# A change to a kernel

A Trainium2 kernel in raw Bass for eight cores. Each change is traced through the code before it is run; then its result is given, and at the end why.

## The inputs

From the reference program:

~~~python
kernel_name = 'mk_prb_d1_jaxref_1024_7b6613'
~~~

The reference program's inputs, by name, type and shape, before any split over the cores:

~~~text
L0_attn_x: float32 [16, 2048, 1024]
L0_attn_wq: float32 [1024, 1024]
L0_attn_wk: float32 [1024, 1024]
L0_attn_wv: float32 [1024, 1024]
L0_attn_wo: float32 [1024, 1024]
L0_attn_pope_bias: float32 [16, 64]
L0_ffn_cn_w1: float32 [1024, 1024]
L0_ffn_cn_b1: float32 [1024]
L0_ffn_cn_w2: float32 [1024, 512]
L0_ffn_cn_b2: float32 [512]
L0_ffn_cn_w3: float32 [512, 256]
L0_ffn_cn_b3: float32 [256]
L0_ffn_cn_w4: float32 [256, 1]
L0_ffn_cn_b4: float32 [1]
L0_ffn_gc_w1: float32 [1024, 512]
L0_ffn_gc_b1: float32 [512]
L0_ffn_gc_w2: float32 [512, 256]
L0_ffn_gc_b2: float32 [256]
L0_ffn_gc_w3: float32 [256, 1]
L0_ffn_gc_b3: float32 [1]
L0_ffn_adaptive_range: float32 [1]
~~~

## The kernel

This version passes the check below. Parts that the changes do not touch are left out, as marked.

~~~python
import numpy as np
import ml_dtypes
import concourse.bass as bass
import concourse.mybir as mybir
from concourse.bass_utils import run_bass_kernel_spmd
F32 = mybir.dt.float32
BF16 = mybir.dt.bfloat16
AF = mybir.ActivationFunctionType
ALU = mybir.AluOpType
AX = mybir.AxisListType
PI = float(np.pi)
S, BATCH, DM, NH = 2048, 2, 1024, 16
D = DM // NH
CK = DM // 128
NP = NH // 2
TB = S // 128
SQC = 1024
QT = 512
NCH = S // QT
C_B1, C_B2, C_B3, C_GB1, C_GB2, C_B4, C_GB3, C_AR, C_POPE, N_SM = 0, 8, 12, 14, 18, 20, 21, 22, 23, 31
class Order:
    def __init__(self):
        self.stages = []
        self.uses = {}
        self.counts = {}
        self.index = {}
        self.place = {}
        self.w = 0
    def add(self, kind, *key, bank=None):
        self.counts[kind] = self.counts.get(kind, 0) + 1
        self.index[(kind,) + key] = self.counts[kind]
        if bank:
            self.uses[bank] = self.uses.get(bank, 0) + 1
            self.place[(kind,) + key] = (bank, self.uses[bank])
        self.stages.append((kind, key))
    def wbank(self):
        self.w += 1
        return f"w{self.w % 2}"
    def nth(self, kind, *key):
        return self.index[(kind,) + key]
    def at(self, kind, *key):
        return self.place[(kind,) + key]
def order_of_work():
    o = Order()
    def qk_unit(s, j, w, ch):
        got = [("qk", s, j, w, ch, c) for c in range(CK)]
        got.append(("qexp", s, j, w, ch))
        got.append(("ln1p", s, j, w, ch))
        if ch % 2:
            got.append(("rope", s, j, w, ch // 2))
        return got
    def v_unit(s, half, tb):
        return [("v", s, half, tb, c) for c in range(CK)] + [("vev", s, half, tb)]
    def put(st):
        first = st[0] in ("qk", "v") and st[-1] == 0
        o.add(*st, bank=o.wbank() if first else None)
    def pv(s, n, later, now):
        j, i = n // 64, n % 64
        key = (s, j, i // 32, i // 16 % 2, i % 16)
        if i % 16 == 0:
            o.add("pvstart", *key[:4], bank="pv0")
            o.uses["pv1"] = o.uses.get("pv1", 0) + 1
        o.add("pv", *key)
        if i % 16 == 15:
            o.add("evac", *key[:4])
            for r in range(4):
                later.append((now + 2 + 2 * r, ("rcp",) + key[:4] + (r,)))
            later.append((now + 10, ("nmul",) + key[:4]))
    def attention(s):
# ... lines 70 to 144 left out
                pos += 1
        for n in (NP * 64 - 2, NP * 64 - 1):
            pv(s, n, later, NP * 64)
        for _, st in later:
            o.add(*st)
    def lnorm(s, tb):
        o.add("lnorm", s, tb)
        o.add("lntr", s, tb, bank=f"s{tb % 2}")
    for s in range(BATCH):
        o.add("ld_wv", s, 0)
        o.add("ld_wqk", s, 0)
        if s:
            o.add("ld_wqk", s, 1)
        o.add("vones", s)
        if s == 0:
            for tb in range(6):
                o.add("ldx0", tb, bank=f"l{tb % 6}")
            o.add("stat", 0, 0)
            o.add("stat", 0, 1)
            lnorm(0, 0)
            units = [(w, ch) for ch in range(NCH) for w in (1, 0)]
            late = []
            for t in range(TB):
                if t + 6 < TB:
                    o.add("ldx0", t + 6, bank=f"l{t % 6}")
                if t == 6:
                    o.add("ld_tabs", s)
                if t + 1 < TB:
                    lnorm(0, t + 1)
                if t == 9:
                    o.add("trig")
                    for r in range(4):
                        o.add("ktab", s, 0, r)
                if t >= 1:
                    for st in v_unit(s, 0, t - 1)[:-1]:
                        put(st)
                if t >= 2:
                    o.add("vev", s, 0, t - 2)
                if t + 2 < TB:
                    o.add("stat", 0, t + 2)
                if t in (10, 11, 12, 13):
                    w, half = t % 2, (t - 10) // 2
                    if half == 0:
                        for ch in range(2):
                            for st in qk_unit(s, 0, w, ch):
                                if st[0] == "rope":
                                    late.append(st)
                                else:
                                    put(st)
                if t in (12, 14):
                    o.add(*late.pop(0))
            for st in v_unit(s, 0, TB - 1)[:-1]:
                put(st)
            o.add("vev", s, 0, TB - 2)
            o.add("vev", s, 0, TB - 1)
            for w in (1, 0):
                for ch in (2, 3):
                    for st in qk_unit(s, 0, w, ch):
                        put(st)
            o.add("ld_wqk", s, 1)
            o.add("ld_small")
        else:
            o.add("ld_tabs", s)
            for r in range(4):
                o.add("ktab", s, 0, r)
            late = []
            for u in range(8):
                for st in qk_unit(s, 0, 1 - u // 4, u % 4):
                    if st[0] == "rope":
                        late.append(st)
                    else:
                        put(st)
                if u >= 2:
                    for st in v_unit(s, 0, u - 2):
                        put(st)
                if u % 2 == 0 and late:
                    o.add(*late.pop())
            for tb in range(6, TB):
                for st in v_unit(s, 0, tb):
                    put(st)
                if tb == 6:
                    o.add(*late.pop())
        attention(s)
        for b in range(2):
            o.add("ldx", s, b, bank=f"x{b}")
        if s == 0:
            o.add("ldu", 0, 1, bank="u0")
        o.add("negw", s)
        def unit(kind, q, ob):
            o.add(kind, s, q, ob, bank=o.wbank())
        due, ready = [], [0, 1]
        def flush(first=True):
            while due and ("fin1", s, due[0]) in o.index:
                tb = due.pop(0)
# ... lines 239 to 242 left out
            for tb in list(ready):
                if first and ("f4t", s, tb // 4, 2) in o.index:
                    ready.remove(tb)
                    o.add("fin1", s, tb)
                    if tb + 2 < TB:
                        o.add("ldx", s, tb + 2, bank=f"x{tb % 2}")
        def fill(units):
            for kind, *key in units:
                if kind == "wo":
                    tb, h = key
                    while h == 0 and tb - 2 in due:
                        flush()
                    o.add("wo", s, tb, h, bank=f"s{tb % 2}" if h == 0 else None)
                    if h:
                        due.append(tb)
                else:
                    unit(kind, *key)
        def norm(tb):
            if s == 0:
                o.add("lnorm", 1, tb)
                if tb + 1 < TB:
                    o.add("ldu", tb + 1, 1, bank="u0")
        def norm_out(tb):
            if s == 0:
                o.add("lntr", 1, tb, bank=f"s{tb % 2}")
        def wo(tb):
            return [("wo", tb, 0), ("wo", tb, 1)]
        def vu(kind, q, lo=0, hi=CK):
            return [(kind, q, ob) for ob in range(lo, hi)]
# ... lines 272 to 278 left out
            def take(n):
                got, pool[:] = pool[:n], pool[n:]
                return got
# ... lines 282 to 327 left out
        for tb in range(14 if s else 12, TB):
# ... lines 329 to 333 left out
def build_program():
    nc = bass.Bass("TRN2", target_bir_lowering=False)
    def inp(name, shape):
        return nc.dram_tensor(name, shape, F32, kind="ExternalInput").ap()
# ... lines 338 to 345 left out
    out_d = nc.dram_tensor("out", [BATCH, S, DM], F32, kind="ExternalOutput").ap()
# ... lines 347 to 352 left out
    A = nc.alloc_sbuf_tensor
# ... lines 354 to 357 left out
    ang, negb, cosb, sinb, msinb = [A(n, [128, NP], F32) for n in ("ang", "negb", "cosb", "sinb", "msinb")]
# ... lines 359 to 373 left out
    def R(name, region, at, width, dtype):
        return nc.alloc_sbuf_tensor_at(name, [128, width], dtype, offset=base + regions[region] + at)
    K = 1024
    xn = R("xn", "xn", 0, CK * S, BF16)
    ai = [R(f"ai{j}", "ai" if j < 4 else "v0", (j % 4) * 4 * K, S, BF16) for j in range(NP)]
    V = [R("V0", "v0", 0, TB * 768, BF16), R("V1", "v1", 0, TB * 768, BF16)]
# ... lines 380 to 393 left out
    Tc, Ts = R("Tc", "tab", 0, S, BF16), R("Ts", "tab", 4 * K, S, BF16)
    TcK, TsK = R("TcK", "tab", 8 * K, S, BF16), R("TsK", "tab", 12 * K, S, BF16)
    mag = [R(f"mag{i}", "tab", (16 + 2 * i) * K, 1024, BF16) for i in range(2)]
    etmp = R("etmp", "tab", 20 * K, 1024, F32)
# ... lines 398 to 406 left out
    ps_s = [nc.alloc_psum_tensor(f"ps_s{i}", [128, 1024], F32) for i in range(2)]
    ps_pv = [nc.alloc_psum_tensor(f"ps_pv{i}", [128, 512], F32) for i in range(2)]
    ps_w = [nc.alloc_psum_tensor(f"ps_w{i}", [128, 512], F32) for i in range(2)]
    o = order_of_work()
    nth, at = o.nth, o.at
    LAST = TB * 4 * NP
# ... lines 413 to 419 left out
    sem = {n: nc.alloc_semaphore(n) for n in names}
    def pw(bank):
        return ps_w[int(bank[1])]
    def pe_program(pe):
        def free(bank, n):
            if n > 1:
                pe.wait_ge(sem[f"{bank}_free"], n - 1)
        pe.wait_ge(sem["ident_ld"], 16)
        for kind, key in o.stages:
            if kind == "lntr":
                s, tb = key
                bank, n = at(kind, *key)
                pe.wait_ge(sem["lnorm_done"], nth("lnorm", s, tb))
                free(bank, n)
                dst = ps_s[tb % 2].bitcast(BF16)
                for c in range(CK):
                    mm = pe.transpose(dst[:, c * 128:(c + 1) * 128], xnb[tb % 2][:, c * 128:(c + 1) * 128], ident[:])
                mm.then_inc(sem[f"{bank}_full"], 1)
            elif kind == "v":
                s, half, tb, c = key
                bank, n = at("v", s, half, tb, 0)
                if c == 0:
                    if tb == 0:
                        pe.wait_ge(sem["wv_ld"], 16 * nth("ld_wv", s, half))
                    if half == 0:
                        b, k = at("lntr", s, tb)
                        pe.wait_ge(sem[f"{b}_free"], k)
                    free(bank, n)
                mm = pe.matmul(pw(bank)[:], xn[:, c * S + tb * 128:c * S + (tb + 1) * 128], wvt[:, c * 512:(c + 1) * 512],
                               start=(c == 0), stop=(c == CK - 1))
                if c == CK - 1:
                    mm.then_inc(sem[f"{bank}_full"], 1)
            elif kind == "qk":
                s, j, w, ch, c = key
                bank, n = at("qk", s, j, w, ch, 0)
                if c == 0:
                    pe.wait_ge(sem[f"wqk_ld{j % 2}"], 16 * (s * 4 + j // 2 + 1))
                    if j == 0:
                        for tb in (4 * ch + 2, 4 * ch + 3):
                            b, k = at("lntr", s, tb)
                            pe.wait_ge(sem[f"{b}_free"], k)
                    free(bank, n)
                mm = pe.matmul(pw(bank)[:], wqk[j % 2][:, (w * CK + c) * 128:(w * CK + c + 1) * 128],
                               xn[:, c * S + ch * 512:c * S + (ch + 1) * 512], start=(c == 0), stop=(c == CK - 1))
                if c == CK - 1:
                    mm.then_inc(sem[f"{bank}_full"], 1)
            elif kind == "score":
                s, j, hh, sq, blk = key
                n = nth("score", *key)
                if hh == 0 and sq == 0 and blk == 0:
                    pe.wait_ge(sem["rope_done"], max(nth("rope", s, j, w, 1) for w in range(2)))
                    if j == 0:
                        for b in range(2):
                            pe.wait_ge(sem[f"s{b}_free"], s_used[(kind,) + key][b])
                if n > 2:
                    pe.wait_ge(sem["exp_done"], n - 2)
                for m in range(2):
                    q0 = sq * SQC + m * 512
                    mm = pe.matmul(ps_s[blk % 2][:, m * 512:(m + 1) * 512], ke[j % 2][hh][:, blk * 128:(blk + 1) * 128],
                                   qe[j % 2][hh][:, q0:q0 + 512], start=True, stop=True)
                mm.then_inc(sem["score_full"], 1)
            elif kind == "pv":
                s, j, hh, sq, blk = key
                n = nth("pv", *key)
                pe.wait_ge(sem["exp_done"], n)
                if blk == 0 and hh == 0 and sq == 0 and j % 4 == 0:
                    pe.wait_ge(sem["ones_done"], 2 * s + 1 + j // 4)
                if hh == 0 and sq == 0 and j in (0, 4):
                    b, k = v_bank[(s, j // 4, blk)]
                    pe.wait_ge(sem[f"{b}_free"], k)
                _, use = at("pvstart", s, j, hh, sq)
                at_v = blk * 768 + j % 4 * 192 + hh * 64
# ... lines 492 to 502 left out
            elif kind == "gc1":
# ... lines 504 to 509 left out
                for ob in range(4):
                    for k in range(CK):
                        mm = pe.matmul(pw(bank)[:, ob:ob + 1], gw1[:, k * 512 + ob * 128:k * 512 + (ob + 1) * 128], gcv[:, k:k + 1],
                                       start=(k == 0), stop=(k == CK - 1))
                mm.then_inc(sem[f"{bank}_full"], 1)
            elif kind == "gc2":
                (s,) = key
# ... lines 517 to 531 left out
            elif kind in ("u", "vv"):
# ... lines 533 to 537 left out
                for k in range(CK):
# ... lines 539 to 543 left out
                    mm = pe.matmul(pw(bank)[:], lhs, xn[:, k * S + q * QT:k * S + (q + 1) * QT], start=(k == 0), stop=(k == CK - 1))
                mm.then_inc(sem[f"{bank}_full"], 1)
            elif kind == "f2":
                s, q, it, ob = key
# ... lines 548 to 551 left out
                for k in range(CK):
                    if ob == 0 and it and k in (0, 4, 6):
                        pe.wait_ge(sem["mixg_done"], 2 * nth("mix", s, q, it, max(1, k // 2)))
                    if ob == 0 and it == 0 and k in (0, CK - 1):
                        for kk in ((CK - 3, CK - 2) if k == 0 else (k,)):
                            hb, hn = at("u", s, q, kk)
                            pe.wait_ge(sem[f"{hb}_free"], hn)
                    mm = pe.matmul(pw(bank)[:], w2t[:, k * 512 + ob * 128:k * 512 + (ob + 1) * 128], h1[q % 2][:, k * QT:(k + 1) * QT],
                                   start=(k == 0), stop=(k == CK - 1))
                mm.then_inc(sem[f"{bank}_full"], 1)
            elif kind == "f3":
                s, q, it, ob = key
                bank, n = at(kind, *key)
                if ob == 0:
                    for kk in (2, 3):
                        hb, hn = at("f2", s, q, it, kk)
                        pe.wait_ge(sem[f"{hb}_free"], hn)
                free(bank, n)
                for k in range(4):
                    mm = pe.matmul(pw(bank)[:], w3t[:, k * 256 + ob * 128:k * 256 + (ob + 1) * 128], h2[:, k * QT:(k + 1) * QT],
                                   start=(k == 0), stop=(k == 3))
                mm.then_inc(sem[f"{bank}_full"], 1)
            elif kind in ("f4b", "f4t"):
                s, q, it = key
                bank, n = at(kind, *key)
                for kk in range(2):
                    hb, hn = at("f3", s, q, it, kk)
                    pe.wait_ge(sem[f"{hb}_free"], hn)
                free(bank, n)
                if kind == "f4b":
                    for k in range(2):
                        mm = pe.matmul(ps_pv[0][:], w4r[:, k * 128:(k + 1) * 128], h3[:, k * QT:(k + 1) * QT], start=(k == 0), stop=(k == 1))
                else:
                    for b in range(4):
                        for k in range(2):
                            mm = pe.matmul(ps_pv[1][:, b:b + 1], h3[:, k * QT + b * 128:k * QT + (b + 1) * 128], w4r[:, k * 128:k * 128 + 1],
                                           start=(k == 0), stop=(k == 1))
                mm.then_inc(sem[f"{bank}_full"], 1)
            elif kind == "wo":
                s, tb, h = key
# ... lines 592 to 600 left out
                if h:
                    mm.then_inc(sem[f"{bank}_full"], 1)
    s_used, v_bank, pv1_off, gone = {}, {}, {}, {"s0": 0, "s1": 0}
    for kind, key in o.stages:
# ... lines 605 to 613 left out
    def act_program(act):
        act.wait_ge(sem["ang_done"], 2)
        act.activation(sinb[:], ang[:], AF.Sin, bias=epsc[:, 2:3], scale=1.0)
        act.activation(negb[:], ang[:], AF.Abs, bias=epsc[:, 2:3], scale=1.0).then_inc(sem["trig_a"], 1)
        act.wait_ge(sem["trig_a"], 1)
        act.activation(cosb[:], negb[:], AF.Sin, bias=epsc[:, 1:2], scale=-1.0).then_inc(sem["trig_a"], 1)
        n_rln = 0
        for kind, key in o.stages:
            if kind == "stat" and key[0] == 0 or kind == "rstd":
                if kind == "stat":
                    s, tb = key
                    lo, hi, need = tb, tb + 1, nth("stat", s, tb)
                else:
                    lo, hi, need = TB, 2 * TB, nth("stat", 1, TB - 1)
                act.wait_ge(sem["mv_done"], need)
                act.activation(rs[:, lo:hi], mv[:, 2 * lo + 1:2 * hi:2], AF.Ln, bias=epsc[:, 0:1], scale=1.0).then_inc(sem["rln_done"], 1)
                n_rln += 1
                act.wait_ge(sem["rln_done"], n_rln)
                act.activation(rs[:, lo:hi], rs[:, lo:hi], AF.Exp, bias=0.0, scale=-0.5).then_inc(sem["rs_done"], 1)
            elif kind == "lntr":
                s, tb = key
                bank, n = at(kind, *key)
                act.wait_ge(sem[f"{bank}_full"], n)
                src = ps_s[tb % 2].bitcast(BF16)[:, 0:CK * 128].rearrange("p (c t) -> p c t", c=CK)
                dst = xn[:].rearrange("p (c t) -> p c t", c=CK)[:, :, tb * 128:(tb + 1) * 128]
                act.copy(dst, src).then_inc(sem[f"{bank}_free"], 1)
            elif kind == "qexp":
                s, j, w, ch = key
                bank, n = at("qk", s, j, w, ch, 0)
                act.wait_ge(sem[f"{bank}_full"], n)
                if nth(kind, *key) > 2:
                    act.wait_ge(sem["ln1p_done"], nth(kind, *key) - 2)
                act.activation(etmp[:, ch % 2 * 512:ch % 2 * 512 + 512], pw(bank)[:], AF.Exp, bias=0.0, scale=1.0).then_inc(sem[f"{bank}_free"], 1)
            elif kind == "ln1p":
                s, j, w, ch = key
                n = nth(kind, *key)
                bank, k = at("qk", s, j, w, ch, 0)
                act.wait_ge(sem[f"{bank}_free"], k)
                half = (n - 1) // 2 + 1
                if half > 2:
                    act.wait_ge(sem["rope_done"], half - 2)
                act.activation(mag[half % 2][:, ch % 2 * 512:ch % 2 * 512 + 512], etmp[:, ch % 2 * 512:ch % 2 * 512 + 512], AF.Ln, bias=1.0, scale=1.0).then_inc(sem["ln1p_done"], 1)
            elif kind == "score":
                s, j, hh, sq, blk = key
                n = nth("score", *key)
                act.wait_ge(sem["score_full"], n)
                if n > 3:
                    pb, pn = (n - 4) // 16, (n - 4) % 16
                    if pn == 15:
                        act.wait_ge(sem["pv1_full"], pv1_uses[pb])
                    else:
                        act.wait_ge(sem["pv_done"], (n - 3) - (n - 3) // 16)
                act.activation(pt[(n - 1) % 3][:], ps_s[blk % 2][:], AF.Exp, bias=-8.0, scale=0.125).then_inc(sem["exp_done"], 1)
            elif kind == "gca":
                (s,) = key
                b, k = at("gc1", s)
                act.wait_ge(sem[f"{b}_free"], k)
                for ob in range(4):
                    g = act.activation(hg1[:, ob:ob + 1], hgp[:, ob:ob + 1], AF.Gelu, bias=sm[:, C_GB1 + ob:C_GB1 + ob + 1], scale=1.0 / S)
                g.then_inc(sem["hg_done"], 1)
            elif kind == "gcb":
                (s,) = key
                act.wait_ge(sem["pv1_full"], at("gc2", s)[1])
                act.activation(hg2[:, 0:1], ps_pv[1][:, 0:1], AF.Gelu, bias=sm[:, C_GB2:C_GB2 + 1], scale=1.0)
                act.activation(hg2[:, 1:2], ps_pv[1][:, 1:2], AF.Gelu, bias=sm[:, C_GB2 + 1:C_GB2 + 2], scale=1.0).then_inc(sem["pv1_free"], 1)
            elif kind == "gcc":
                (s,) = key
                act.wait_ge(sem["pv1_full"], at("gc3", s)[1])
                if s:
                    act.wait_ge(sem["cA_done"], s)
                act.activation(tgf[:], ps_pv[1][:, 0:1], AF.Tanh, bias=gtmp[:, 0:1], scale=0.5).then_inc(sem["pv1_free"], 1)
            elif kind == "u":
                s, q, ob = key
                bank, n = at(kind, *key)
                act.wait_ge(sem[f"{bank}_full"], n)
                act.activation(h1[q % 2][:, ob * QT:(ob + 1) * QT], pw(bank)[:], AF.Gelu, bias=sm[:, C_B1 + ob:C_B1 + ob + 1], scale=1.0)
                act.copy(ut_[q % 2][:, ob * QT:(ob + 1) * QT], pw(bank)[:]).then_inc(sem[f"{bank}_free"], 1)
            elif kind == "mix":
                s, q, it, g = key
# ... lines 693 to 695 left out
                for e in range(2):
                    ob = 2 * g + e
                    act.activation(h1[q % 2][:, ob * QT:(ob + 1) * QT], src[:, e * QT:(e + 1) * QT], AF.Gelu,
                                   bias=sm[:, C_B1 + ob:C_B1 + ob + 1], scale=1.0).then_inc(sem["mixg_done"], 1)
            elif kind in ("f2", "f3"):
                s, q, it, ob = key
                bank, n = at(kind, *key)
                dst, off = {"f2": (h2, C_B2), "f3": (h3, C_B3)}[kind]
                act.wait_ge(sem[f"{bank}_full"], n)
                act.activation(dst[:, ob * QT:(ob + 1) * QT], pw(bank)[:], AF.Gelu, bias=sm[:, off + ob:off + ob + 1], scale=1.0).then_inc(sem[f"{bank}_free"], 1)
            elif kind == "f4b":
                s, q, it = key
                bank, n = at(kind, *key)
                act.wait_ge(sem["pv0_full"], n)
                if nth(kind, *key) > 1:
                    act.wait_ge(sem["cb_done"], nth(kind, *key) - 1)
                act.activation(tz[:], ps_pv[0][:], AF.Tanh, bias=gtmp2[:], scale=0.5).then_inc(sem["pv0_free"], 1)
            elif kind == "f4t":
                s, q, it = key
                bank, n = at(kind, *key)
                act.wait_ge(sem["pv1_full"], n)
                if nth(kind, *key) > 2:
                    act.wait_ge(sem["ct_done"], nth(kind, *key) - 2)
                act.activation(tzt[q % 2][:], ps_pv[1][:, 0:4], AF.Tanh, bias=gtmp2[:], scale=0.5).then_inc(sem["pv1_free"], 1)
            elif kind == "fin1":
                s, tb = key
                q, b, i = tb // 4, tb % 4, tb % 2
                n = nth(kind, *key)
                sc, k1, k2 = [cf[q % 2][k][:, b:b + 1] for k in (5, 9, 10)]
                act.wait_ge(sem["coef_done"], s * NCH + q + 1)
                act.wait_ge(sem[f"x{i}_ld"], 16 * at("ldx", s, tb)[1])
                if at("ldx", s, tb)[1] > 1:
                    act.wait_ge(sem[f"out{i}_st"], 16 * (at("ldx", s, tb)[1] - 1))
                act.activation(yt[i][:, 0:256], xt[i][:, 0:256], AF.Identity, bias=k1, scale=sc)
                act.activation(yt[i][:, 256:768], xt[i][:, 256:768], AF.Identity, bias=k2, scale=sc)
                act.activation(yt[i][:, 768:1024], xt[i][:, 768:1024], AF.Identity, bias=k1, scale=sc).then_inc(sem["y_done"], 1)
    gtmp2 = A("gtmp2", [128, 1], F32)
    pv1_uses = []
    for kind, key in o.stages:
# ... lines 735 to 737 left out
    for kind, key in o.stages:
        if kind == "mix":
            mix_steps[key] = nth(kind, *key)
    def prev_chunk(s, q):
        return (s, q - 1) if q else (s - 1, NCH - 1)
    def dve_program(v):
        v.memset(epsc[:, 0:1], 1e-5)
        v.memset(epsc[:, 1:2], 0.5 * PI)
        v.memset(epsc[:, 2:3], PI)
        v.memset(gtmp[:], 0.0).then_inc(sem["ang_done"], 1)
        v.wait_ge(sem["small_ld"], 16)
        v.tensor_scalar(ang[:], sm[:, C_POPE:C_POPE + NP], 0.0, -2 * PI, ALU.min, ALU.max).then_inc(sem["ang_done"], 1)
        v.wait_ge(sem["ang_done"], 2)
        v.tensor_scalar(gtmp[:, 0:1], sm[:, C_GB3:C_GB3 + 1], 0.5, None, ALU.mult)
        v.tensor_scalar(gtmp2[:], sm[:, C_B4:C_B4 + 1], 0.5, None, ALU.mult)
        v.tensor_scalar(cB[:], sm[:, C_AR:C_AR + 1], 0.3, None, ALU.mult).then_inc(sem["cB_done"], 1)
        n_coef = n_twist = 0
        for kind, key in o.stages:
            if kind == "trig":
                v.wait_ge(sem["trig_a"], 2)
                v.tensor_scalar(cosb[:], cosb[:], -1.0, None, ALU.mult)
                v.tensor_copy(msinb[:], sinb[:]).then_inc(sem["trig_done"], 1)
                v.wait_ge(sem["trig_done"], 1)
                v.tensor_scalar(sinb[:], sinb[:], -1.0, None, ALU.mult).then_inc(sem["trig_done"], 1)
            elif kind == "ktab":
                s, j, r = key
                n = nth(kind, *key)
                if n == 1:
                    v.wait_ge(sem["trig_done"], 2)
                if r == 0:
                    if j == 0:
                        v.wait_ge(sem["tabs_ld"], 32 * (s + 1))
                    else:
                        v.wait_ge(sem["rope_done"], max(nth("rope", s, j - 1, w, 1) for w in range(2)))
                    v.tensor_scalar(TcK[:], Ts[:], msinb[:, j:j + 1], None, ALU.mult).then_inc(sem["ktab_done"], 1)
                elif r == 1:
                    v.tensor_scalar(TsK[:], Tc[:], sinb[:, j:j + 1], None, ALU.mult).then_inc(sem["ktab_done"], 1)
                elif r == 2:
                    v.wait_ge(sem["ktab_done"], n - 2)
                    v.scalar_tensor_tensor(TcK[:], Tc[:], cosb[:, j:j + 1], TcK[:], ALU.mult, ALU.add).then_inc(sem["ktab_done"], 1)
                else:
                    v.wait_ge(sem["ktab_done"], n - 2)
                    v.scalar_tensor_tensor(TsK[:], Ts[:], cosb[:, j:j + 1], TsK[:], ALU.mult, ALU.add).then_inc(sem["ktab_done"], 1)
            elif kind == "stat":
                s, tb = key
                n = nth(kind, *key)
                src = ut[tb % 2] if s else lx[tb % 6]
                b, k = at("ldu", tb, 0) if s else at("ldx0", tb)
                v.wait_ge(sem[f"{b}_ld"], 16 * k)
                if n > 2:
                    v.wait_ge(sem["mv_done"], n - 2)
                v.bn_stats(bst[n % 2][:, 0:6], src[:, 0:512])
                v.bn_stats(bst[n % 2][:, 6:12], src[:, 512:1024]).then_inc(sem["bst_done"], 1)
                v.wait_ge(sem["bst_done"], n)
                v.bn_aggr(mv[:, 2 * (s * TB + tb):2 * (s * TB + tb) + 2], bst[n % 2][:]).then_inc(sem["mv_done"], 1)
            elif kind == "lnorm":
                s, tb = key
                n = nth(kind, *key)
                src = ut[0] if s else lx[tb % 6]
                k = s * TB + tb
                v.wait_ge(sem["rs_done"], tb + 1 if s == 0 else TB + 1)
                v.wait_ge(sem["mv_done"], nth("stat", s, tb))
                if s:
                    b, c = at("ldu", tb, 1)
                    v.wait_ge(sem[f"{b}_ld"], 16 * c)
                if n > 2:
                    ps, ptb = divmod(n - 3, TB)
                    b, c = at("lntr", ps, ptb)
                    v.wait_ge(sem[f"{b}_full"], c)
                v.tensor_scalar(xnb[tb % 2][:], src[:], mv[:, 2 * k:2 * k + 1], rs[:, k:k + 1], ALU.subtract, ALU.mult).then_inc(sem["lnorm_done"], 1)
            elif kind == "vev":
                s, half, tb = key
                bank, n = at("v", s, half, tb, 0)
                v.wait_ge(sem[f"{bank}_full"], n)
                dst = V[half][:, tb * 768:(tb + 1) * 768].rearrange("p (a x d) -> p a x d", a=4, x=3)[:, :, 0:3:2, :]
                v.tensor_copy(dst, pw(bank)[:].rearrange("p (a x d) -> p a x d", a=4, x=2)).then_inc(sem[f"{bank}_free"], 1)
            elif kind == "rope":
                s, j, w, half = key
                n = nth(kind, *key)
                v.wait_ge(sem["ln1p_done"], 2 * n)
                if w:
                    v.wait_ge(sem["ktab_done"], nth("ktab", s, j, 3))
                cs_, sn_ = (TcK, TsK) if w else (Tc, Ts)
                dst = (ke if w else qe)[j % 2]
                c0 = half * 1024
                for hh in range(2):
                    lo = hh * 64
                    v.tensor_mul(dst[hh][0:64, c0:c0 + 1024], mag[n % 2][lo:lo + 64, :], cs_[lo:lo + 64, c0:c0 + 1024])
                    op = v.tensor_mul(dst[hh][64:128, c0:c0 + 1024], mag[n % 2][lo:lo + 64, :], sn_[lo:lo + 64, c0:c0 + 1024])
                op.then_inc(sem["rope_done"], 1)
            elif kind == "evac":
                s, j, hh, sq = key
                n = nth(kind, *key)
                _, use = at("pvstart", *key)
                if n > 1:
                    v.wait_ge(sem["nmul_done"], 2 * (n - 1))
                v.wait_ge(sem["pv0_full"], use)
                v.tensor_copy(stg[:, 0:512], ps_pv[0][:]).then_inc(sem["pv0_free"], 1)
# ... lines 836 to 851 left out
            elif kind == "gcsum":
                s, c = key
                for tb in (TB - 2, TB - 1):
                    b, k = at("lntr", s, tb)
                    v.wait_ge(sem[f"{b}_free"], k)
                v.reduce_sum(gcv[:, c:c + 1], xn[:, c * S:(c + 1) * S], axis=AX.X).then_inc(sem["gcsum_done"], 1)
            elif kind == "gc1":
                (s,) = key
                bank, n = at(kind, *key)
                v.wait_ge(sem[f"{bank}_full"], n)
                v.tensor_copy(hgp[:], pw(bank)[:, 0:4]).then_inc(sem[f"{bank}_free"], 1)
            elif kind == "gcc":
                (s,) = key
                v.wait_ge(sem["cB_done"], 1)
                v.wait_ge(sem["pv1_free"], at("gc3", s)[1])
                v.tensor_scalar(cA[:], tgf[:], 0.7, None, ALU.mult).then_inc(sem["gtmp_done"], 1)
                v.wait_ge(sem["gtmp_done"], 2 * s + 1)
                v.tensor_mul(cA[:], cA[:], sm[:, C_AR:C_AR + 1]).then_inc(sem["gtmp_done"], 1)
                v.wait_ge(sem["gtmp_done"], 2 * s + 2)
                v.tensor_scalar(cA[:], cA[:], 0.1, None, ALU.add).then_inc(sem["cA_done"], 1)
            elif kind == "f4b":
                s, q, it = key
# ... lines 874 to 877 left out
                if k > 1:
                    v.wait_ge(sem["mix_done"], 4 * (k - 1))
                v.tensor_scalar(cb[it][:], tz[:], cB[:], cA[:], ALU.mult, ALU.add).then_inc(sem["cb_done"], 1)
                if it:
                    e = 2 * (k // 2 - 1)
# ... lines 883 to 887 left out
            elif kind == "f4t":
# ... lines 889 to 891 left out
                v.wait_ge(sem["pv1_free"], n)
                v.tensor_scalar(ct[q % 2][it][:], tzt[q % 2][:], cB[:], cA[:], ALU.mult, ALU.add).then_inc(sem["ct_done"], 1)
                if it == 2:
                    m, al, be, m1, m2, sc, br, nbr, mr, k1, k2 = cf[q % 2]
# ... lines 896 to 898 left out
                    if s * NCH + q >= 2:
                        v.wait_ge(sem["twist_done"], 4 * (s * NCH + q - 1))
                    v.wait_ge(sem["ct_done"], k)
                    def step(op):
                        op.then_inc(sem["coef_step"], 1)
# ... lines 904 to 925 left out
            elif kind == "vv":
                s, q, ob = key
                bank, n = at(kind, *key)
                v.wait_ge(sem[f"{bank}_full"], n)
                v.tensor_copy(vt_[q % 2][:, ob * QT:(ob + 1) * QT], pw(bank)[:]).then_inc(sem[f"{bank}_free"], 1)
            elif kind == "negw":
                (s,) = key
                v.wait_ge(sem["w1_ld"], 16 * (s + 1))
                v.wait_ge(sem["pv1_full"], pv1_uses[4 * NP * (s + 1) - 1])
                v.tensor_scalar(nw1[:], w1t[:, 2 * DM:6 * DM], -1.0, None, ALU.mult).then_inc(sem["negw_done"], 1)
            elif kind == "mix":
                s, q, it, g = key
# ... lines 938 to 941 left out
                if g == 0:
                    for ob in (CK - 2, CK - 1):
                        b, k = at("u", s, q, ob)
                        v.wait_ge(sem[f"{b}_free"], k)
                    v.wait_ge(sem["cb_done"], nth("f4b", s, q, it - 1))
                if it == 1:
                    for ob in (2 * g, 2 * g + 1):
                        b, k = at("vv", s, q, ob)
                        v.wait_ge(sem[f"{b}_free"], k)
                    c_ = cb[0][:].unsqueeze(1).broadcast_to([128, 2, QT])
                    m2 = mx[g % 2][:].rearrange("p (a t) -> p a t", a=2)
# ... lines 953 to 958 left out
                else:
                    a_ = alb[:].unsqueeze(1).broadcast_to([128, 2, QT])
                    b_ = cb[1][:].unsqueeze(1).broadcast_to([128, 2, QT])
                    v.wait_ge(sem["al_step"], 2 * (s * NCH + q + 1))
                    v.wait_ge(sem["mix_done"], nth("mix", s, q, 1, 3))
                    v.tensor_mul(u2, u2, a_)
# ... lines 965 to 976 left out
                op.then_inc(sem["twist_done"], 1)
            elif kind == "fin2":
                s, tb = key
                i = tb % 2
                bank, k = at("wo", s, tb, 0)
                v.wait_ge(sem["twist_done"], nth("fin1", s, tb))
                v.wait_ge(sem[f"{bank}_full"], k)
                v.tensor_add(yt[i][:], ps_s[tb % 2][:], yt[i][:]).then_inc(sem[f"{bank}_free"], 1)
    def pool_program(pool):
        for kind, key in o.stages:
            if kind == "ld_wv":
                s, half = key
                if half:
                    b, n = at("v", s, 0, TB - 1, 0)
                    pool.wait_ge(sem[f"{b}_full"], n)
                elif s:
                    b, n = at("vv", s - 1, NCH - 1, CK - 1)
                    pool.wait_ge(sem[f"{b}_full"], n)
                pool.dma_start(wvt[:], wv_d[half]).then_inc(sem["wv_ld"], 16)
            elif kind == "ld_wqk":
                s, j = key
                if j >= 2:
                    for w in range(2):
                        b, n = at("qk", s, j - 2, w, NCH - 1, 0)
                        pool.wait_ge(sem[f"{b}_full"], n)
                elif s:
                    b, n = at("vv", s - 1, NCH - 1, CK - 1)
                    pool.wait_ge(sem[f"{b}_full"], n)
                pool.dma_start(wqk[j % 2][:], wqk_d[j]).then_inc(sem[f"wqk_ld{j % 2}"], 16)
            elif kind == "vones":
                (s,) = key
                if s:
                    b, n = at("wo", s - 1, TB - 1, 0)
                    pool.wait_ge(sem[f"{b}_full"], n)
                pool.memset(V[0][:].rearrange("p (b x d) -> p b x d", x=3, d=64)[:, :, 1, :], 1.0).then_inc(sem["ones_done"], 1)
            elif kind == "ld_small":
                pool.dma_start(w3t[:], w3_d).then_inc(sem["wsm_ld"], 16)
                pool.dma_start(gw2t[:], g2_d).then_inc(sem["wsm_ld"], 16)
                pool.dma_start(w4r[:], w4_d).then_inc(sem["wsm_ld"], 16)
                pool.dma_start(gw3r[:], g3_d).then_inc(sem["wsm_ld"], 16)
            elif kind == "ones1":
                (s,) = key
                if s == 0:
                    pool.wait_ge(sem["lnorm_done"], TB)
                else:
                    for i in range(2):
                        pool.wait_ge(sem[f"out{i}_st"], 16 * at("ldx", s - 1, TB - 2 + i)[1])
                pool.memset(V[1][:].rearrange("p (b x d) -> p b x d", x=3, d=64)[:, :, 1, :], 1.0).then_inc(sem["ones_done"], 1)
            elif kind == "ld_w1":
                (s,) = key
                b, n = at("qk", s, NP - 1, 1, NCH - 1, 0)
                pool.wait_ge(sem[f"{b}_full"], n)
                pool.dma_start(w1t[:], w1_d).then_inc(sem["w1_ld"], 16)
            elif kind == "ld_wo":
                (s,) = key
                pool.wait_ge(sem["rope_done"], nth("rope", s, NP - 1, 1, 1))
                pool.dma_start(w2t[:], w2_d).then_inc(sem["w2_ld"], 16)
                pool.dma_start(woT[:], wo_d).then_inc(sem["wo_ld"], 16)
    def sp_program(sp):
        for kind, key in o.stages:
            if kind == "ldx0":
                (tb,) = key
                b, n = at(kind, *key)
                if n > 1:
                    sp.wait_ge(sem["lnorm_done"], tb - 5)
                if tb == 1:
                    sp.dma_start(sm[:], sm_d).then_inc(sem["small_ld"], 16)
                    sp.dma_start(ident[:], ident_d).then_inc(sem["ident_ld"], 16)
                sp.dma_start(lx[tb % 6][:], x_d[0, tb * 128:(tb + 1) * 128, :]).then_inc(sem[f"{b}_ld"], 16)
            elif kind == "ld_tabs":
                (s,) = key
                if s:
                    b, n = at("wo", s - 1, TB - 1, 0)
                    sp.wait_ge(sem[f"{b}_full"], n)
                sp.dma_start(Tc[:], tc_d).then_inc(sem["tabs_ld"], 16)
                sp.dma_start(Ts[:], ts_d).then_inc(sem["tabs_ld"], 16)
            elif kind == "ldu":
                tb, again = key
                b, n = at(kind, *key)
                if again:
                    if tb:
                        sp.wait_ge(sem["lnorm_done"], nth("lnorm", 1, tb - 1))
                    else:
                        sp.wait_ge(sem["mv_done"], nth("stat", 1, TB - 1))
                elif tb >= 2:
                    sp.wait_ge(sem["mv_done"], nth("stat", 1, tb - 2))
                sp.dma_start(ut[0 if again else tb % 2][:], x_d[1, tb * 128:(tb + 1) * 128, :]).then_inc(sem[f"{b}_ld"], 16)
            elif kind == "ld_gw1":
# ... lines 1065 to 1075 left out
            elif kind == "store":
                s, tb = key
                b, n = at("wo", s, tb, 0)
                sp.wait_ge(sem[f"{b}_free"], n)
                sp.dma_start(out_d[s, tb * 128:(tb + 1) * 128, :], yt[tb % 2][:]).then_inc(sem[f"out{tb % 2}_st"], 16)
        for i in range(2):
# ... lines 1082 to 1089 left out
_NC_CACHE = {}
def _get_nc(S, BATCH):
    key = (S, BATCH)
    if key not in _NC_CACHE:
        _NC_CACHE[key] = build_program()
    return _NC_CACHE[key]
# ... lines 1096 to 1104 left out
    def f32(a):
        return np.ascontiguousarray(np.asarray(a, np.float32))
    def rows(w):
        w = f32(w)
        return f32(w.reshape(w.shape[0] // 128, 128, w.shape[1]).transpose(1, 0, 2).reshape(128, -1))
    def cols(b):
        return f32(b).reshape(-1, 128).T
# ... lines 1112 to 1139 left out
~~~

## The check

Each version is built for the chip and then run in the instruction-level simulator with its race detector on. The run must end, and the outputs must be finite and agree with the reference within bounds. A version can fail by a data race, a semaphore race, a deadlock, NaN or inf, wrong values, a read of memory that it has not written, or a refusal by the build. The simulator fills memory that was never written with NaN and refuses most reads of bytes that still belong to an earlier tile.

## Change 1, to the kernel above

~~~diff
--- before.py
+++ after.py
@@ -160,47 +160,40 @@
             for tb in range(6):
                 o.add("ldx0", tb, bank=f"l{tb % 6}")
             o.add("stat", 0, 0)
+            lnorm(0, 0)
             o.add("stat", 0, 1)
-            lnorm(0, 0)
-            units = [(w, ch) for ch in range(NCH) for w in (1, 0)]
-            late = []
+            o.add("stat", 0, 2)
+            values = list(range(TB))
+            def value_unit(t):
+                if values and values[0] < t:
+                    for st in v_unit(s, 0, values.pop(0)):
+                        put(st)
+                    return True
             for t in range(TB):
                 if t + 6 < TB:
                     o.add("ldx0", t + 6, bank=f"l{t % 6}")
-                if t == 6:
+                if t == 3:
                     o.add("ld_tabs", s)
-                if t + 1 < TB:
-                    lnorm(0, t + 1)
-                if t == 9:
                     o.add("trig")
                     for r in range(4):
                         o.add("ktab", s, 0, r)
-                if t >= 1:
-                    for st in v_unit(s, 0, t - 1)[:-1]:
+                if t + 1 < TB:
+                    lnorm(0, t + 1)
+                if t + 3 < TB:
+                    o.add("stat", 0, t + 3)
+                if t >= 4 and t % 4 < 2:
+                    for st in qk_unit(s, 0, 1 - t % 4, t // 4 - 1):
                         put(st)
-                if t >= 2:
-                    o.add("vev", s, 0, t - 2)
-                if t + 2 < TB:
-                    o.add("stat", 0, t + 2)
-                if t in (10, 11, 12, 13):
-                    w, half = t % 2, (t - 10) // 2
-                    if half == 0:
-                        for ch in range(2):
-                            for st in qk_unit(s, 0, w, ch):
-                                if st[0] == "rope":
-                                    late.append(st)
-                                else:
-                                    put(st)
-                if t in (12, 14):
-                    o.add(*late.pop(0))
-            for st in v_unit(s, 0, TB - 1)[:-1]:
-                put(st)
-            o.add("vev", s, 0, TB - 2)
-            o.add("vev", s, 0, TB - 1)
+                    if t % 4 == 0 and t > 4:
+                        value_unit(t)
+                else:
+                    value_unit(t)
             for w in (1, 0):
-                for ch in (2, 3):
-                    for st in qk_unit(s, 0, w, ch):
-                        put(st)
+                for st in qk_unit(s, 0, w, 3):
+                    put(st)
+                value_unit(TB)
+            while value_unit(TB):
+                pass
             o.add("ld_wqk", s, 1)
             o.add("ld_small")
         else:
@@ -466,8 +459,9 @@
             elif kind == "score":
                 s, j, hh, sq, blk = key
                 n = nth("score", *key)
+                if hh == 0 and blk == 0:
+                    pe.wait_ge(sem["rope_done"], max(nth("rope", s, j, 1, 1), nth("rope", s, j, 0, sq)))
                 if hh == 0 and sq == 0 and blk == 0:
-                    pe.wait_ge(sem["rope_done"], max(nth("rope", s, j, w, 1) for w in range(2)))
                     if j == 0:
                         for b in range(2):
                             pe.wait_ge(sem[f"s{b}_free"], s_used[(kind,) + key][b])
@@ -637,6 +631,12 @@
                 src = ps_s[tb % 2].bitcast(BF16)[:, 0:CK * 128].rearrange("p (c t) -> p c t", c=CK)
                 dst = xn[:].rearrange("p (c t) -> p c t", c=CK)[:, :, tb * 128:(tb + 1) * 128]
                 act.copy(dst, src).then_inc(sem[f"{bank}_free"], 1)
+            elif kind == "vev" and key[1] == 0:
+                s, half, tb = key
+                bank, n = at("v", s, half, tb, 0)
+                act.wait_ge(sem[f"{bank}_full"], n)
+                dst = V[0][:, tb * 768:(tb + 1) * 768].rearrange("p (a x d) -> p a x d", a=4, x=3)[:, :, 0:3:2, :]
+                act.copy(dst, pw(bank)[:].rearrange("p (a x d) -> p a x d", a=4, x=2)).then_inc(sem[f"{bank}_free"], 1)
             elif kind == "qexp":
                 s, j, w, ch = key
                 bank, n = at("qk", s, j, w, ch, 0)
@@ -759,16 +759,11 @@
                 v.tensor_copy(msinb[:], sinb[:]).then_inc(sem["trig_done"], 1)
                 v.wait_ge(sem["trig_done"], 1)
                 v.tensor_scalar(sinb[:], sinb[:], -1.0, None, ALU.mult).then_inc(sem["trig_done"], 1)
-            elif kind == "ktab":
+            elif kind == "ktab" and key[1]:
                 s, j, r = key
                 n = nth(kind, *key)
-                if n == 1:
-                    v.wait_ge(sem["trig_done"], 2)
                 if r == 0:
-                    if j == 0:
-                        v.wait_ge(sem["tabs_ld"], 32 * (s + 1))
-                    else:
-                        v.wait_ge(sem["rope_done"], max(nth("rope", s, j - 1, w, 1) for w in range(2)))
+                    v.wait_ge(sem["rope_done"], max(nth("rope", s, j - 1, w, 1) for w in range(2)))
                     v.tensor_scalar(TcK[:], Ts[:], msinb[:, j:j + 1], None, ALU.mult).then_inc(sem["ktab_done"], 1)
                 elif r == 1:
                     v.tensor_scalar(TsK[:], Tc[:], sinb[:, j:j + 1], None, ALU.mult).then_inc(sem["ktab_done"], 1)
@@ -805,7 +800,7 @@
                     b, c = at("lntr", ps, ptb)
                     v.wait_ge(sem[f"{b}_full"], c)
                 v.tensor_scalar(xnb[tb % 2][:], src[:], mv[:, 2 * k:2 * k + 1], rs[:, k:k + 1], ALU.subtract, ALU.mult).then_inc(sem["lnorm_done"], 1)
-            elif kind == "vev":
+            elif kind == "vev" and key[1] == 1:
                 s, half, tb = key
                 bank, n = at("v", s, half, tb, 0)
                 v.wait_ge(sem[f"{bank}_full"], n)
@@ -992,6 +987,8 @@
                 elif s:
                     b, n = at("vv", s - 1, NCH - 1, CK - 1)
                     pool.wait_ge(sem[f"{b}_full"], n)
+                else:
+                    pool.wait_ge(sem["l0_ld"], 16)
                 pool.dma_start(wvt[:], wv_d[half]).then_inc(sem["wv_ld"], 16)
             elif kind == "ld_wqk":
                 s, j = key
@@ -1002,7 +999,24 @@
                 elif s:
                     b, n = at("vv", s - 1, NCH - 1, CK - 1)
                     pool.wait_ge(sem[f"{b}_full"], n)
+                else:
+                    pool.wait_ge(sem["lnorm_done"], 14 if j else 1)
                 pool.dma_start(wqk[j % 2][:], wqk_d[j]).then_inc(sem[f"wqk_ld{j % 2}"], 16)
+            elif kind == "ktab" and key[1] == 0:
+                s, j, r = key
+                n = nth(kind, *key)
+                if r == 0:
+                    pool.wait_ge(sem["trig_done"], 2)
+                    pool.wait_ge(sem["tabs_ld"], 32 * (s + 1))
+                    pool.tensor_scalar(TcK[:], Ts[:], msinb[:, 0:1], None, ALU.mult).then_inc(sem["ktab_done"], 1)
+                elif r == 1:
+                    pool.tensor_scalar(TsK[:], Tc[:], sinb[:, 0:1], None, ALU.mult).then_inc(sem["ktab_done"], 1)
+                elif r == 2:
+                    pool.wait_ge(sem["ktab_done"], n - 2)
+                    pool.scalar_tensor_tensor(TcK[:], Tc[:], cosb[:, 0:1], TcK[:], ALU.mult, ALU.add).then_inc(sem["ktab_done"], 1)
+                else:
+                    pool.wait_ge(sem["ktab_done"], n - 2)
+                    pool.scalar_tensor_tensor(TsK[:], Ts[:], cosb[:, 0:1], TsK[:], ALU.mult, ALU.add).then_inc(sem["ktab_done"], 1)
             elif kind == "vones":
                 (s,) = key
                 if s:
@@ -1010,6 +1024,7 @@
                     pool.wait_ge(sem[f"{b}_full"], n)
                 pool.memset(V[0][:].rearrange("p (b x d) -> p b x d", x=3, d=64)[:, :, 1, :], 1.0).then_inc(sem["ones_done"], 1)
             elif kind == "ld_small":
+                pool.wait_ge(sem["lnorm_done"], TB)
                 pool.dma_start(w3t[:], w3_d).then_inc(sem["wsm_ld"], 16)
                 pool.dma_start(gw2t[:], g2_d).then_inc(sem["wsm_ld"], 16)
                 pool.dma_start(w4r[:], w4_d).then_inc(sem["wsm_ld"], 16)
~~~

### Trace

1. The diff in order:
 - `order_of_work`, s == 0: `lnorm(0, 0)` comes before `stat` 1, and `stat` runs three ahead. `ld_tabs`, `trig` and `ktab` move to t == 3. V units go through `value_unit`, and qk units run at t = 4, 5, 8, 9, 12, 13 and after the loop, so the w/ch order changes (banks w0/w1, `etmp`, `mag`, ropes).
 - PE `score`: the `rope_done` wait is split per `sq`.
 - ACT: `vev` of half 0 is copied by ACT into V[0] and raises `w*_free`.
 - DVE: `ktab` only for j ≥ 1, `vev` only for half 1.
 - Pool: waits on `l0_ld`, `lnorm_done` 1, 14 and TB before loads; `ktab` for j = 0 (TcK, TsK, `ktab_done`).

2. Statistics and norms. DVE runs stat 0, lnorm 0, stat 1, stat 2. lnorm 0 waits for `rs_done` 1, which ACT raises in its stat 0 stage, ahead of its lntr 0. At trip t, lnorm t+1 needs `rs_done` t+2, and stat t+1 was placed at least two stages earlier. Slot reuse: ldx0 t+6 waits `tb - 5` = t+1, which is lnorm t. No cycle and no early overwrite here.

3. Trig at t = 3. DVE waits `trig_a` 2, raised by ACT's preamble, which needs `ang_done` 2 and through it `small_ld` from SP at tb == 1. All precede. `cosb` is written before the two ops that raise `trig_done`; Pool's wait for 2 covers it, as the Trainium skill describes the VectorE queue as strict FIFO with one datapath and a drain per op.

4. Pool `ktab`. For s = 0 the counts are 1 to 4; r == 2 waits 1 and r == 3 waits 2, which closes the in-place read of TcK and TsK. All operands are SBUF, so the PSUM ban on GpSimd is not met, and each Q7 core reads its own partitions. For s = 1 the counts are 33 to 36. `tabs_ld` 64 follows the wait on the last `wo` of s = 0, which follows the earlier ropes and scores. DVE's j = 1 block is behind `rope_done` of j = 0, whose w = 1 rope waited on `ktab_done` 4. The Trainium skill does not say whether `scalar_tensor_tensor` exists on Pool; no printed line forbids it.

5. Pool loads. `pool.wait_ge(sem["l0_ld"], 16)` can be met only by the first load of slot 0, since the second waits for lnorm 0. `ld_wqk` j = 0 waits `lnorm_done` 1; j = 1 waits 14, after the loop's stages. None depends on a later Pool instruction.

6. ACT `vev`. The bank's `_full` count comes from PE, and PE waits n−1 on `_free` before reuse, so increments by ACT and DVE on one free semaphore stay serial. Reading PSUM and writing bf16 to SBUF is legal for ScalarE. The matching DVE branch is narrowed to `key[1] == 1`, so no evacuation is doubled.

7. The qk order. The call is `qk_unit(s, 0, 1 - t % 4, t // 4 - 1)` with parameters `(s, j, w, ch)`:
 - t = 4: w 1, ch 0 (n = 1)
 - t = 5: w 0, ch 0 (n = 2)
 - t = 8: w 1, ch 1 (n = 3), then rope 1 for w 1, half 0
 - t = 9: w 0, ch 1 (n = 4), then rope 2
 - t = 12, 13: ch 2 (n = 5, 6)
 - tail: ch 3 (n = 7, 8), each with a rope.

 The old order kept both chunks of one half adjacent in n: w 1 ch 0, w 1 ch 1. Does the consumer still match?

8. `ln1p` is untouched: `half = (n - 1) // 2 + 1`, writing `mag[half % 2][:, ch % 2 * 512:ch % 2 * 512 + 512]`.
 - n = 1: half 1, mag[1][0:512], from w 1
 - n = 2: half 1, mag[1][0:512], from w 0, over the previous data
 - n = 3: half 2, mag[0][512:1024], from w 1
 - n = 4: half 2, mag[0][512:1024], from w 0, over the previous data.

 Under the old order n = 2 had ch 1 and filled mag[1][512:1024].

9. `rope` is untouched too: rope 1 waits `v.wait_ge(sem["ln1p_done"], 2 * n)` = 2 and reads `mag[n % 2][lo:lo + 64, :]`, which is mag[1][0:1024]. Columns 512 to 1023 have been written by nobody: n = 5 and n = 6 write mag[1][0:512] again. `mag` sits at 18 KiB of the `tab` region. Printed writers of that region before this point are Tc, Ts (0 to 8 KiB), TcK, TsK (8 to 16 KiB) and `etmp` (from 20 KiB), so none supplies mag[1][512:1024]. Those bytes are NaN in the simulator. Rope 2 likewise reads mag[0][0:512], never written.

10. Can another wait delay rope 1 until good data is there? No later `ln1p` writes that half of mag[1] in this block, so timing does not matter. `ke[0][0][0:64, 512:1024]` is computed from that half. The first half would also hold w 0's values in a w 1 table.

11. Remaining places. `etmp` is indexed by `ch % 2`, so n = 1 and 2 share [0:512]. qexp waits `ln1p_done` n−2 only. Between n = 1 and 2, ACT's stat 8 self-wait on `rln_done` lies after ln1p 1. Between n = 5 and 6 no stat remains, so qexp 6 may overwrite what ln1p 5 reads, with only ACT's FIFO between them. That is a possible same-engine hazard, but rope 1 precedes it: DVE must pass rope 1 before lnorm 14, and lntr 14 precedes qexp 6 on ACT.

12. The score wait: `max(rope(1,1), rope(0,sq))` gives 3 for sq 0 and 4 for sq 1, consistent with the new order. It closes, but the data under it is bad.

13. Weighing. The certain fault on every schedule is rope 1 multiplying mag[1][512:1024], never written. The etmp overlap is later and only possible. The bytes are NaN fill rather than another tile's data; the forecast is non-finite values on the way to the output, and a report as an unwritten read is the near alternative.

Verdict before the run: it produces NaN or inf (chance of passing: 3 in 100).

### Result

The version was refused by the build.

~~~text
ValueError: I-20311: Engine Pool is invalid for TensorScalarPtr instruction. Must be DVE. A scalar_tensor_tensor runs only on the Vector engine (DVE), and the compiler refuses the program. Use nc.vector.scalar_tensor_tensor
  line 1119, in kernel: nc = _get_nc(S, bpc)
  line 1109, in _get_nc: _NC_CACHE[key] = build_program()
  line 1102, in build_program: block.gpsimd(pool_program)
  line 1016, in pool_program: pool.scalar_tensor_tensor(TcK[:], Tc[:], cosb[:, 0:1], TcK[:], ALU.mult, ALU.add).then_inc(sem["ktab_done"], 1)
~~~

## Trying a fix

The build refuses `pool.scalar_tensor_tensor` at `r == 2` of the j = 0 `ktab`: that instruction runs only on DVE. The change moved it to Pool; the `r == 3` line has the same slip. Pool's two `tensor_scalar` calls were built before it, so they stay, and DVE takes `r` 2 and 3. DVE's first wait must then be `n - 1`: a wait for 1, then for 2, could be met by Pool's first increment and DVE's own. Behind the refusal lies the interleaved qk order: units 1 and 2 both address mag[1][0:512] and `etmp[0:512]`. A repair keeping that order needs `mag` chosen by the rope's number, `etmp` by the unit's number, and rope 1 waiting for `ln1p` 3, rope 3 for 7.

~~~diff
--- before.py
+++ after.py
@@ -644,5 +644,6 @@
                 if nth(kind, *key) > 2:
                     act.wait_ge(sem["ln1p_done"], nth(kind, *key) - 2)
-                act.activation(etmp[:, ch % 2 * 512:ch % 2 * 512 + 512], pw(bank)[:], AF.Exp, bias=0.0, scale=1.0).then_inc(sem[f"{bank}_free"], 1)
+                e0 = (nth(kind, *key) - 1) % 2 * 512
+                act.activation(etmp[:, e0:e0 + 512], pw(bank)[:], AF.Exp, bias=0.0, scale=1.0).then_inc(sem[f"{bank}_free"], 1)
             elif kind == "ln1p":
                 s, j, w, ch = key
@@ -650,8 +651,9 @@
                 bank, k = at("qk", s, j, w, ch, 0)
                 act.wait_ge(sem[f"{bank}_free"], k)
-                half = (n - 1) // 2 + 1
+                half = nth("rope", s, j, w, ch // 2)
+                e0 = (n - 1) % 2 * 512
                 if half > 2:
                     act.wait_ge(sem["rope_done"], half - 2)
-                act.activation(mag[half % 2][:, ch % 2 * 512:ch % 2 * 512 + 512], etmp[:, ch % 2 * 512:ch % 2 * 512 + 512], AF.Ln, bias=1.0, scale=1.0).then_inc(sem["ln1p_done"], 1)
+                act.activation(mag[half % 2][:, ch % 2 * 512:ch % 2 * 512 + 512], etmp[:, e0:e0 + 512], AF.Ln, bias=1.0, scale=1.0).then_inc(sem["ln1p_done"], 1)
             elif kind == "score":
                 s, j, hh, sq, blk = key
@@ -760,5 +762,5 @@
                 v.wait_ge(sem["trig_done"], 1)
                 v.tensor_scalar(sinb[:], sinb[:], -1.0, None, ALU.mult).then_inc(sem["trig_done"], 1)
-            elif kind == "ktab" and key[1]:
+            elif kind == "ktab" and (key[1] or key[2] >= 2):
                 s, j, r = key
                 n = nth(kind, *key)
@@ -769,5 +771,5 @@
                     v.tensor_scalar(TsK[:], Tc[:], sinb[:, j:j + 1], None, ALU.mult).then_inc(sem["ktab_done"], 1)
                 elif r == 2:
-                    v.wait_ge(sem["ktab_done"], n - 2)
+                    v.wait_ge(sem["ktab_done"], n - 1)
                     v.scalar_tensor_tensor(TcK[:], Tc[:], cosb[:, j:j + 1], TcK[:], ALU.mult, ALU.add).then_inc(sem["ktab_done"], 1)
                 else:
@@ -810,5 +812,5 @@
                 s, j, w, half = key
                 n = nth(kind, *key)
-                v.wait_ge(sem["ln1p_done"], 2 * n)
+                v.wait_ge(sem["ln1p_done"], nth("ln1p", s, j, w, 2 * half + 1))
                 if w:
                     v.wait_ge(sem["ktab_done"], nth("ktab", s, j, 3))
@@ -1012,10 +1014,4 @@
                 elif r == 1:
                     pool.tensor_scalar(TsK[:], Tc[:], sinb[:, 0:1], None, ALU.mult).then_inc(sem["ktab_done"], 1)
-                elif r == 2:
-                    pool.wait_ge(sem["ktab_done"], n - 2)
-                    pool.scalar_tensor_tensor(TcK[:], Tc[:], cosb[:, 0:1], TcK[:], ALU.mult, ALU.add).then_inc(sem["ktab_done"], 1)
-                else:
-                    pool.wait_ge(sem["ktab_done"], n - 2)
-                    pool.scalar_tensor_tensor(TsK[:], Ts[:], cosb[:, 0:1], TsK[:], ALU.mult, ALU.add).then_inc(sem["ktab_done"], 1)
             elif kind == "vones":
                 (s,) = key
~~~

Pool keeps counts 1 and 2 of `ktab_done`, DVE adds 3 and 4 after waiting for both, and Pool reaches its pair without needing DVE's. Each rope now reads two written halves of `mag`, and `etmp` alternates with the `n - 2` wait. Elsewhere the new indices likely equal the old ones, which rests on left-out stages. The remaining risks are those stages, region overlaps that are not printed, and a later refusal of Pool's `tensor_scalar`; a pass is likelier than not. Chance of passing: 77 in 100.

The patched version passed the check.

The run confirms that the patched version builds and passes; it was not run on a chip. The patch cures the refusal, but gives up part of the change: `r` 2 and 3 of the j = 0 `ktab` return to DVE. The `mag`, `etmp`, rope-wait and `n - 1` hunks were not tested apart, so none is proven alone. That other blocks keep their old indices was a guess at left-out lines. The run reports no further fault.

## Why change 1 failed

The deciding rule is about the instruction alone: `scalar_tensor_tensor` runs only on DVE. It comes from the build's message, and no buffer or order enters into it. Before the change both calls were issued on `v`, which kept them legal.

The `mag` fault was never run. Its rule is that writer and reader must choose a slot by the same number; before the change the adjacent chunks of one w made `(n - 1) // 2 + 1` the rope's number.

On a chip. The build refuses this version, so no program exists and nothing reaches a chip.

The trace in hindsight. Step 4 went wrong. It reached the deciding call and moved on because "no printed line forbids it", taking SBUF operands as enough. A warning sign was printed: in the kernel before the change, each printed `scalar_tensor_tensor` is on `v`. Step 13 then dropped the doubt.

The `mag` indexing in steps 7 to 9 holds, but it was not run; "Those bytes are NaN" in step 9 goes too far, and so does "NaN fill" in step 13, since some users of the region are left out. The patched version lacks this fault: `half = nth("rope", s, j, w, ch // 2)` picks the slot, and the rope waits for `nth("ln1p", s, j, w, 2 * half + 1)`.

Step 11 missed the same possible `etmp` overlap at n = 7 and 8; `e0 = (n - 1) % 2 * 512`, with its twin in `qexp`, removes both. Step 3 leaned on the drain, which the Trainium skill's page "VectorE: DVE Perf Modes" says is no data-visibility fence.

To carry over. When a change moves a compute call to another engine, check that the instruction itself exists there, besides its memories and waits. `scalar_tensor_tensor` is refused on Pool, whatever its operands.
